# A change to a kernel

A Trainium2 kernel in raw Bass for eight cores. Each change is traced through the code before it is run; then its result is given, and at the end why.

## The inputs

From the reference program:

~~~python
kernel_name = 'mk_adj_resnorm_d1_adj_r2_4d41e1'
_drawn_inputs = setup_inputs
def setup_inputs(seed: int=0):
    np.random.seed(seed)
    _w = jnp.asarray
    def _rec_inputs():
        import jax
        import jax.numpy as jnp
        _gk = jax.random.key(seed)
        x = -0.003407 + 1.001 * jax.random.normal(jax.random.fold_in(_gk, 1), (64, 128, 64), jnp.float32)
        _w = (1.0 + jnp.arange(128, dtype=jnp.float32)) ** (-0.5)
        _w = _w / _w.mean()
        _pij = jnp.clip(0.125 * _w[:, None] * _w[None, :], 0.0, 1.0)
        _a = jax.random.uniform(jax.random.fold_in(_gk, 2), (64, 128, 128)) < _pij
        _a = jnp.logical_or(_a, jnp.swapaxes(_a, -1, -2))
        _a = jnp.logical_or(_a, jnp.eye(128, dtype=bool))
        _af = _a.astype(jnp.float32)
        _af = _af * jax.random.uniform(jax.random.fold_in(_gk, 3), (64, 128, 128), jnp.float32, 0.05, 0.999994)
        adj = _af
        return (x, adj)
    x, adj = _rec_inputs()
    def _L0_gnn_setup():
        import jax, jax.numpy as jnp
        import numpy as np
        B, N, F_IN, H = (4, 256, 64, 128)
        key = jax.random.key(seed)
        ks = jax.random.split(key, 14)
        s = lambda fan_in: 1.0 / np.sqrt(fan_in)
        inp = {'x': jax.random.normal(ks[0], (B, N, F_IN), dtype=jnp.float32), 'adj': jax.random.uniform(ks[1], (B, N, N), dtype=jnp.float32), 'skip_conn': 0, 'W_e1': jax.random.uniform(ks[2], (2 * F_IN, H), minval=-s(2 * F_IN), maxval=s(2 * F_IN)), 'b_e1': jax.random.uniform(ks[3], (H,), minval=-s(2 * F_IN), maxval=s(2 * F_IN)), 'W_e2': jax.random.uniform(ks[4], (H, H), minval=-s(H), maxval=s(H)), 'b_e2': jax.random.uniform(ks[5], (H,), minval=-s(H), maxval=s(H)), 'W_n1': jax.random.uniform(ks[6], (H, H), minval=-s(H), maxval=s(H)), 'b_n1': jax.random.uniform(ks[7], (H,), minval=-s(H), maxval=s(H)), 'W_n2': jax.random.uniform(ks[8], (H, H), minval=-s(H), maxval=s(H)), 'b_n2': jax.random.uniform(ks[9], (H,), minval=-s(H), maxval=s(H)), 'W_out': jax.random.uniform(ks[10], (F_IN + H, F_IN), minval=-s(F_IN + H), maxval=s(F_IN + H)), 'b_out': jax.random.uniform(ks[11], (F_IN + H,), minval=-s(F_IN + H), maxval=s(F_IN + H))[:F_IN]}
        return inp
    _L0_gnn_all = _L0_gnn_setup()
    _L0_gnn_in = {k: v for k, v in _L0_gnn_all.items() if k in ('W_e1', 'b_e1', 'W_e2', 'b_e2', 'W_n1', 'b_n1', 'W_n2', 'b_n2', 'W_out', 'b_out')}
    del _L0_gnn_all
    return {'x': x, 'adj': adj, 'L0_gnn_W_e1': _L0_gnn_in['W_e1'], 'L0_gnn_b_e1': _L0_gnn_in['b_e1'], 'L0_gnn_W_e2': _L0_gnn_in['W_e2'], 'L0_gnn_b_e2': _L0_gnn_in['b_e2'], 'L0_gnn_W_n1': _L0_gnn_in['W_n1'], 'L0_gnn_b_n1': _L0_gnn_in['b_n1'], 'L0_gnn_W_n2': _L0_gnn_in['W_n2'], 'L0_gnn_b_n2': _L0_gnn_in['b_n2'], 'L0_gnn_W_out': _L0_gnn_in['W_out'], 'L0_gnn_b_out': _L0_gnn_in['b_out']}
def setup_inputs(seed=0):
    import zlib
    import numpy as np
    out = dict(_drawn_inputs(seed))
    spreads = {}
    factors = {'L0_gnn_b_e1': 4.353, 'L0_gnn_b_n1': 8.0, 'L0_gnn_b_n2': 3.846}
    for name, (base, spread) in spreads.items():
        noise = np.random.default_rng([zlib.crc32(name.encode()), seed]).standard_normal(out[name].shape)
        drawn = base * np.exp(spread * noise) if base else spread * noise
        out[name] = jnp.asarray(drawn.astype(out[name].dtype))
    for name, factor in factors.items():
        out[name] = (out[name] * factor).astype(out[name].dtype)
    return out
~~~

## The kernel

This version passes the check below. Lines that stand in the diff are not repeated here, as marked.

~~~python
from contextlib import ExitStack
import concourse.bass as bass
from concourse import mybir
ALU = mybir.AluOpType
ACT = mybir.ActivationFunctionType
F32 = mybir.dt.float32
BF16 = mybir.dt.bfloat16
CORES = 8
TJ = 8
BANK = 512
Z_RING = 3
Y_RING = 5
P_RING = 3
A_RING = 6
CHUNK = 4
# ... lines 16 to 27 stand in the diff
    PAIRS = TILES // 2
    ALL = TILES * B
# ... lines 30 to 35 stand in the diff
        def ps(name, shape):
            return ctx.enter_context(nc.psum_tensor(name, shape, F32))
        def sem(name):
            return ctx.enter_context(nc.semaphore(name))
        first_pack = sb("first_pack", [F + 1, 2 * H + N])
        w_v, w_u = first_pack[:, 0:H], first_pack[:, H:2 * H]
        first_x = first_pack[:, 2 * H:2 * H + N]
        w_e2_sb = sb("w_e2_sb", [H, H])
        w_n1_sb = sb("w_n1_sb", [H, H])
        w_n2_sb = sb("w_n2_sb", [H, H])
        w_out_x = sb("w_out_x", [F + 1, F])
        w_out_h = sb("w_out_h", [H, F])
        eye_sb = sb("eye_sb", [F, F])
        b_e2_sb = sb("b_e2_sb", [H, 1])
        neg_b_e2 = sb("neg_b_e2", [H, 1])
        b_n1_sb = sb("b_n1_sb", [H, 1])
        b_n2_sb = sb("b_n2_sb", [H, 1])
        b_wide = sb("b_wide", [H, N])
        b_rows = sb("b_rows", [N, H])
        mean_x = sb("mean_x", [F + 1, 1])
        mean_h = sb("mean_h", [H, 1])
        spare_x = sb("spare_x", [F + 1, F])
        spare_h = sb("spare_h", [H, F])
# ... lines 59 to 87 stand in the diff
        x_in = sem("x_in")
        adj_nat_in = sem("adj_nat_in")
        ones_set = sem("ones_set")
        neg_b_set = sem("neg_b_set")
        root_in_set = sem("root_in_set")
        zeros_set = sem("zeros_set")
        eps_set = sem("eps_set")
        first_adj_in = [sem(f"first_adj_in_{t}") for t in range(CHUNK)]
        adj_in = [sem(f"adj_in_{s}") for s in range(A_RING)]
        vu_done = sem("vu_done")
        vu_saved = sem("vu_saved")
        first_y_dve = sem("first_y_dve")
        first_y_act = sem("first_y_act")
        y_sum = sem("y_sum")
        y_ready = sem("y_ready")
# ... lines 103 to 108 stand in the diff
        b_wide_set = sem("b_wide_set")
        rows_mm = sem("rows_mm")
        rows_set = sem("rows_set")
        node_mm = sem("node_mm")
        node_act = sem("node_act")
        squared = sem("squared")
        root_done = sem("root_done")
# ... lines 116 to 132 stand in the diff
            def adj_chunk(c):
                if c >= A_RING:
                    sp.wait_ge(z_free, freed((c - A_RING) * CHUNK + CHUNK - 1, 1))
                b, q = divmod(c, TILES // CHUNK)
# ... lines 137 to 171 stand in the diff
                        pool.wait_ge(z_ready, 4 * (pair - Y_RING + 1))
# ... lines 173 to 182 stand in the diff
        @block.scalar
# ... lines 184 to 195 stand in the diff
                slot = y_ring[:, pair % Y_RING, lo:, :]
                nc.scalar.activation(slot, slot, ACT.Relu).then_inc(y_ready, 1)
            def sum_wide(tile):
                b, t = divmod(tile, TILES)
# ... lines 200 to 210 stand in the diff
                act.wait_ge(node_weights_in, DMA * len(node_weights))
                nc.scalar.activation(spare_h[:], w_out_h[:], ACT.Copy, scale=-1.0 / F, accum_out=mean_h[:]
                                     ).then_inc(means_done, 1)
                act.wait_ge(eye_added, 1)
                nc.scalar.activation(spare_x[:], w_out_x[:], ACT.Copy, scale=-1.0 / F, accum_out=mean_x[:]
                                     ).then_inc(means_done, 1)
                act.wait_ge(means_done, 2)
                nc.scalar.activation(w_out_h[:], w_out_h[:], ACT.Identity, bias=mean_h[:]
                                     ).then_inc(out_weights_set, 1)
                nc.scalar.activation(w_out_x[:], w_out_x[:], ACT.Identity, bias=mean_x[:]
# ... lines 221 to 286 stand in the diff
                if c == 0:
                    dve.wait_ge(first_adj_in[tile], DMA)
                elif tile % CHUNK == 0:
                    dve.wait_ge(adj_in[c % A_RING], DMA * (c // A_RING + (c % A_RING != 0)))
            def adj_of(tile):
                return adj_wide[:, tile // CHUNK % A_RING, tile % CHUNK]
            def narrow_half(tile, half):
                b, t = divmod(tile, TILES)
                dve.wait_ge(z_ready, 2 * tile + half + 1)
                for n in range(half * HALF, (half + 1) * HALF):
                    j = t * TJ + n
# ... lines 298 to 333 stand in the diff
                    tile = TILES * b + t
                    adj_landed(tile)
                    for half in range(2):
                        if not wide(tile):
                            narrow_half(tile, half)
# ... lines 339 to 366 stand in the diff
                    pe.wait_ge(z_free, freed(tile - Z_RING, half))
                at = tile % 2 * TJ + half * HALF
                y = y_ring[:, tile // 2 % Y_RING, at:at + HALF, :].rearrange("p j i -> p (j i)")
                z = z_ps[:, tile % Z_RING, half * HALF:(half + 1) * HALF, :].rearrange("p j i -> p (j i)")
                nc.tensor.matmul(z, w_e2_sb[:], y, start=True, stop=True).then_inc(z_ready, 1)
# ... lines 372 to 402 stand in the diff
                                 start=True, stop=True)
            pe.wait_ge(edge_weights_in, DMA * len(edge_weights))
            for b in range(B):
# ... lines 406 to 419 stand in the diff
    import concourse.bacc as bacc
    from concourse.bass_utils import run_bass_kernel_spmd
    def laid(a):
        return np.ascontiguousarray(a)
    def column(a):
        return laid(np.asarray(a).reshape(-1, 1))
    def row(a):
        return laid(np.asarray(a).reshape(1, -1))
    x, adj = np.asarray(x), np.asarray(adj)
    x_t, adj_t, adj_n = x.transpose(2, 0, 1), adj.transpose(0, 2, 1), adj.transpose(1, 0, 2)
    w_e1, hidden = np.asarray(L0_gnn_W_e1), np.asarray(L0_gnn_W_e2).shape[0]
    for_v = np.concatenate([w_e1[x.shape[2]:], np.zeros((1, hidden), w_e1.dtype)])
    for_u = np.concatenate([w_e1[:x.shape[2]], row(L0_gnn_b_e1)])
    ones = np.ones((1, x.shape[1]), x.dtype)
    weights = {
        "w_e2": laid(L0_gnn_W_e2), "b_e2": column(L0_gnn_b_e2),
        "w_n1": laid(L0_gnn_W_n1), "b_n1": column(L0_gnn_b_n1),
        "w_n2": laid(L0_gnn_W_n2), "b_n2": column(L0_gnn_b_n2),
        "w_out": laid(L0_gnn_W_out), "b_out": row(L0_gnn_b_out), "eye": np.eye(x.shape[2], dtype=x.dtype),
    }
    per_core = x.shape[0] // CORES
    in_maps = []
    for core in range(CORES):
# ... lines 443 to 450 stand in the diff
    out = nc.dram_tensor("out", (per_core,) + x.shape[1:], F32, kind="ExternalOutput").ap()
    build_gnn(nc, *args, out)
    result = run_bass_kernel_spmd(nc, in_maps, core_ids=list(range(CORES)))
    return np.concatenate([core["out"] for core in result.results], axis=0)
~~~

## The check

Each version is built for the chip and then run in the instruction-level simulator with its race detector on. The run must end, and the outputs must be finite and agree with the reference within bounds. A version can fail by a data race, a semaphore race, a deadlock, NaN or inf, wrong values, a read of memory that it has not written, or a refusal by the build. The simulator fills memory that was never written with NaN and refuses most reads of bytes that still belong to an earlier tile. The race detector takes semaphore waits and drains, with what follows from them, as order. Queue order serves between TensorE's matmuls and transposes, except in the row-tile case below; on another engine it does not order a compute instruction's write after an earlier compute instruction's read, whatever the distance. It also counts as data races, when nothing orders them, two engines on one PSUM bank and 32-partition quadrant, reads included; two matmuls from different row tiles of one tiling mode into one bank and quadrant; and two Pool instructions in which different Q7 cores both read or both write the same 16 partitions, the cores being counted from each operand's start partition. A wait on an engine's compute instruction covers its earlier compute instructions. Most reads of SBUF or PSUM bytes last written under another tensor's name are refused, padding included.

## Change 1, to the kernel above

~~~diff
--- before.py
+++ after.py
@@ -16,12 +16,16 @@
 FIRST_Y = 3
 WARM_UP = 4
 WIDE = (2, 4, 6, 10, 12, 14)
+LAST_WIDE = (2, 4, 6, 9, 11, 13)
 DMA = 16
 LN_EPS = 1e-5
-PE_UV, PE_ROWS, PE_NODE = 1, 9, (4, 8, 13)
-ACT_UV, ACT_PREP, ACT_ROWS, ACT_NODE, ACT_ROOT = 1, 2, 6, (2, 5), 7
-DVE_NORM = (0, 1, 2, 3, 4)
-def build_gnn(nc, x_t, adj_t, adj_n, pack, w_e2, b_e2, w_n1, b_n1, w_n2, b_n2, w_out, b_out, eye, out):
+GROUPS = ((0, 1), (2, 3), (4, 5), (6,), (7,))
+UV_PARTS = ((1, 5), (5, 8))
+PE_UV, PE_ROWS, PE_NODE = ((0, 8), (1, 10)), (1, 6), (4, 7, 11)
+ACT_UV, ACT_PREP, ACT_ROWS, ACT_NODE, ACT_ROOT = ((0, 5), (1, 6)), (1, 1), (1, 4), (2, 4), 6
+DVE_NORM = (25, 26, 27, 29, 30)
+def build_gnn(nc, x_t, adj_t, adj_n, adj_first, pack, w_e2, b_e2, w_n1, b_n1, w_n2, b_n2, w_out, b_out,
+              eye, out):
     F, B, N = x_t.shape
     H = w_e2.shape[0]
     TILES = N // TJ
@@ -30,6 +34,7 @@
     CHUNKS = ALL // CHUNK
     HALF = BANK // N
     assert N == 128 and H == 128 and TJ == 2 * HALF
+    assert sum(GROUPS, ()) == tuple(range(B)) and all(len(g) <= 2 for g in GROUPS)
     with ExitStack() as ctx:
         def sb(name, shape, dt=F32):
             return ctx.enter_context(nc.sbuf_tensor(name, shape, dt))
@@ -59,29 +64,30 @@
         x_ones = sb("x_ones", [F + 1, B, N])
         adj_nat = sb("adj_nat", [N, B, N])
         adj_wide = sb("adj_wide", [H, A_RING, CHUNK, TJ, N])
-        vu = sb("vu", [H, 2, 2, N])
+        vu = sb("vu", [H, 2, B, N])
         y_ring = sb("y_ring", [H, Y_RING, 2 * TJ, N])
         prod = sb("prod", [H, P_RING, TJ, N])
-        agg = sb("agg", [H, 2, N])
-        node1 = sb("node1", [H, N])
-        node2 = sb("node2", [H, N])
+        agg = sb("agg", [H, B, N])
+        node1 = sb("node1", [H, 2 * N])
+        node2 = sb("node2", [H, 2 * N])
         squares = sb("squares", [N, F])
-        total = sb("total", [N, 1])
-        var4 = sb("var4", [N, 1])
-        inv2 = sb("inv2", [N, 1])
-        std = sb("std", [N, 1])
-        rstd = sb("rstd", [N, 1])
+        total = sb("total", [N, 2])
+        var4 = sb("var4", [N, 2])
+        inv2 = sb("inv2", [N, 2])
+        std = sb("std", [N, 2])
+        rstd = sb("rstd", [N, 2])
         quarter_eps = sb("quarter_eps", [N, 1])
-        y_out = sb("y_out", [N, 2, F])
+        y_out = sb("y_out", [N, 2, 2, F])
         root_in = sb("root_in", [N, 1])
         zeros = sb("zeros", [H, BANK], BF16)
         z_ps = ps("z_ps", [H, Z_RING, TJ, N])
-        vu_bank = ps("vu_bank", [H, BANK])
-        vu_ps = vu_bank[:, 0:2 * N]
+        act_bank = ps("act_bank", [H, BANK])
+        first_vu = act_bank[:, 0:2 * N]
+        wide_sums = act_bank[:, 2 * N:3 * N].rearrange("p (s t n) -> p s t n", s=2, n=TJ)
         node_bank = ps("node_bank", [H, BANK])
-        node_ps = node_bank[:, 0:N]
-        dev_ps = node_bank[:, N:N + F]
-        std2 = node_bank[:, N + F:N + F + 1]
+        node_ps = node_bank[:, 0:2 * N]
+        dev_ps = node_bank[:, 2 * N:2 * N + 2 * F]
+        std2 = node_bank[:, 2 * N + 2 * F:2 * N + 2 * F + 2]
         first_pack_in = sem("first_pack_in")
         edge_weights_in = sem("edge_weights_in")
         node_weights_in = sem("node_weights_in")
@@ -103,6 +109,7 @@
         z_ready = sem("z_ready")
         z_free = sem("z_free")
         wide_summed = sem("wide_summed")
+        wide_saved = sem("wide_saved")
         eye_added = sem("eye_added")
         means_done = sem("means_done")
         out_weights_set = sem("out_weights_set")
@@ -116,17 +123,21 @@
         norm_step = sem("norm_step")
         stored = [sem(f"stored_{s}") for s in range(2)]
         NORM = len(DVE_NORM)
+        LAST = len(GROUPS) - 1
         edge_weights = ((w_e2_sb[:], w_e2), (b_e2_sb[:], b_e2))
         node_weights = ((w_n1_sb[:], w_n1), (w_n2_sb[:], w_n2), (w_out_x[0:F], w_out[0:F]),
                         (w_out_x[F:F + 1], b_out), (w_out_h[:], w_out[F:F + H]), (b_n1_sb[:], b_n1),
                         (b_n2_sb[:], b_n2), (eye_sb[:], eye))
+        ends = {group[-1] + 1: g for g, group in enumerate(GROUPS)}
         def wide(tile):
-            return tile % TILES in WIDE
+            return tile % TILES in (LAST_WIDE if tile // TILES == B - 1 else WIDE)
         def wides(tile):
             return sum(wide(n) for n in range(tile + 1))
         def freed(tile, half):
             before = sum(1 if wide(n) else 2 for n in range(tile))
             return before + (1 if wide(tile) else half + 1)
+        def vu_saves(b):
+            return 1 if b == 0 else 3 if b < UV_PARTS[1][0] else 5
         block = ctx.enter_context(nc.Block())
         @block.sync
         def _(sp):
@@ -137,35 +148,38 @@
                 src = adj_t[b, q * CHUNK * TJ:(q + 1) * CHUNK * TJ, :].rearrange("j i -> (j i)")
                 sp.dma_start(adj_wide[:, c % A_RING].rearrange("p t j i -> p (t j i)"),
                              src.partition_broadcast(H)).then_inc(adj_in[c % A_RING], DMA)
-            def store(b):
-                sp.wait_ge(norm_step, NORM * (b + 1))
-                sp.dma_start(out[b], y_out[:, b % 2, :]).then_inc(stored[b % 2], DMA)
+            def store(g):
+                first, size = GROUPS[g][0], len(GROUPS[g])
+                sp.wait_ge(norm_step, NORM * (g + 1))
+                sp.dma_start(out[first:first + size].rearrange("b n f -> n b f"), y_out[:, g % 2, 0:size, :]
+                             ).then_inc(stored[g % 2], DMA)
             sp.dma_start(first_pack[:], pack).then_inc(first_pack_in, DMA)
             for dst, src in edge_weights:
                 sp.dma_start(dst, src).then_inc(edge_weights_in, DMA)
             for t in range(CHUNK):
-                src = adj_t[0, t * TJ:(t + 1) * TJ, :].rearrange("j i -> (j i)")
-                sp.dma_start(adj_wide[:, 0, t].rearrange("p j i -> p (j i)"), src.partition_broadcast(H)
+                sp.dma_start(adj_wide[:, 0, t].rearrange("p j i -> p (j i)"), adj_first[t]
                              ).then_inc(first_adj_in[t], DMA)
-                if t == 1:
-                    sp.dma_start(x_ones[0:F], x_t).then_inc(x_in, DMA)
             adj_chunk(1)
+            sp.dma_start(x_ones[0:F], x_t).then_inc(x_in, DMA)
+            adj_chunk(2)
             for dst, src in node_weights:
                 sp.dma_start(dst, src).then_inc(node_weights_in, DMA)
+            adj_chunk(3)
             sp.dma_start(adj_nat[:], adj_n).then_inc(adj_nat_in, DMA)
-            for c in range(2, CHUNKS):
+            for c in range(4, CHUNKS):
                 adj_chunk(c)
-                b, q = divmod(c, TILES // CHUNK)
-                if q == TILES // CHUNK - 1 and b >= 3:
-                    store(b - 3)
-            for b in range(B - 3, B):
-                store(b)
-            for s in range(2):
-                sp.wait_ge(stored[s], DMA * (B // 2))
+                if c == 19:
+                    store(0)
+                if c == 27:
+                    store(1)
+            for g in range(2, LAST + 1):
+                store(g)
+            sp.wait_ge(stored[0], DMA * (LAST // 2 + 1))
+            sp.wait_ge(stored[1], DMA * ((LAST + 1) // 2))
         @block.gpsimd
         def _(pool):
             for b in range(B):
-                pool.wait_ge(vu_saved, b + 1)
+                pool.wait_ge(vu_saved, vu_saves(b))
                 for p in range(PAIRS):
                     pair = PAIRS * b + p
                     if pair >= Y_RING:
@@ -173,10 +187,10 @@
                     lo, at = max(0, FIRST_Y - 2 * pair) * TJ, p * 2 * TJ
                     if lo >= 2 * TJ:
                         continue
-                    v = vu[:, b % 2, 0, :].unsqueeze(1).broadcast_to([H, 2 * TJ - lo, N])
-                    u = vu[:, b % 2, 1, at + lo:at + 2 * TJ].unsqueeze(2).broadcast_to([H, 2 * TJ - lo, N])
+                    v = vu[:, 0, b, :].unsqueeze(1).broadcast_to([H, 2 * TJ - lo, N])
+                    u = vu[:, 1, b, at + lo:at + 2 * TJ].unsqueeze(2).broadcast_to([H, 2 * TJ - lo, N])
                     nc.gpsimd.tensor_tensor(y_ring[:, pair % Y_RING, lo:, :], v, u, ALU.add).then_inc(y_sum, 1)
-                    if pair == 4:
+                    if pair == PAIRS + 1:
                         pool.wait_ge(node_weights_in, DMA * len(node_weights))
                         nc.gpsimd.tensor_tensor(w_out_x[0:F], w_out_x[0:F], eye_sb[:], ALU.add
                                                 ).then_inc(eye_added, 1)
@@ -184,12 +198,15 @@
         def _(act):
             act.wait_ge(root_in_set, 1)
             nc.scalar.activation(root_in[:], root_in[:], ACT.Sqrt)
-            def save_vu(b):
-                act.wait_ge(vu_done, b + 1)
-                if b >= 2:
-                    act.wait_ge(y_sum, PAIRS * (b - 1) - FIRST_Y // 2)
-                nc.scalar.activation(vu[:, b % 2].rearrange("p s i -> p (s i)"), vu_ps, ACT.Copy
+            def save_first_vu():
+                act.wait_ge(vu_done, 1)
+                nc.scalar.activation(vu[:, :, 0, :], first_vu.rearrange("p (s i) -> p s i", s=2), ACT.Copy
                                      ).then_inc(vu_saved, 1)
+            def save_vu(part, side):
+                lo, hi = UV_PARTS[part]
+                act.wait_ge(vu_done, 2 + 2 * part + side)
+                nc.scalar.activation(vu[:, side, lo:hi, :].rearrange("p b i -> p (b i)"),
+                                     node_bank[:, 0:(hi - lo) * N], ACT.Copy).then_inc(vu_saved, 1)
             def relu_y(pair):
                 act.wait_ge(y_sum, pair + 1 - FIRST_Y // 2)
                 lo = max(0, FIRST_Y - 2 * pair) * TJ
@@ -200,11 +217,18 @@
                 act.wait_ge(z_free, freed(tile, 1))
                 for n in range(TJ):
                     p = prod[:, (wides(tile) - 1) % P_RING, n, :]
-                    ins = nc.scalar.activation(p, p, ACT.Copy,
-                                               accum_out=agg[:, b % 2, t * TJ + n:t * TJ + n + 1])
+                    if b == B - 1:
+                        to = agg[:, b, t * TJ + n:t * TJ + n + 1]
+                    else:
+                        to = wide_sums[:, b % 2, WIDE.index(t), n:n + 1]
+                    ins = nc.scalar.activation(p, p, ACT.Copy, accum_out=to)
                 ins.then_inc(wide_summed, 1)
+            def save_wide(b):
+                act.wait_ge(wide_summed, wides(TILES * (b + 1) - 1))
+                to = agg[:, b, :].rearrange("p (a t n) -> p a t n", a=2, n=2 * TJ)[:, :, 1:4, 0:TJ]
+                nc.scalar.activation(to, wide_sums[:, b % 2, 0:len(WIDE), :].rearrange(
+                    "p (a t) n -> p a t n", a=2), ACT.Copy).then_inc(wide_saved, 1)
             def prepare():
-                act.wait_ge(edge_weights_in, DMA * len(edge_weights))
                 act.wait_ge(zeros_set, 1)
                 nc.scalar.activation(b_wide[:], zeros[:, 0:N], ACT.Identity, bias=b_e2_sb[:]
                                      ).then_inc(b_wide_set, 1)
@@ -221,66 +245,74 @@
                                      ).then_inc(out_weights_set, 1)
             def save_rows():
                 act.wait_ge(rows_mm, 1)
-                nc.scalar.activation(b_rows[:], node_ps, ACT.Copy).then_inc(rows_set, 1)
-            def node_relu(b, layer):
+                nc.scalar.activation(b_rows[:], node_ps[:, 0:N], ACT.Copy).then_inc(rows_set, 1)
+            def node_relu(g, layer):
                 dst, bias = ((node1, b_n1_sb), (node2, b_n2_sb))[layer]
-                act.wait_ge(node_mm, 3 * b + layer + 1)
-                nc.scalar.activation(dst[:], node_ps, ACT.Relu, bias=bias[:]).then_inc(node_act, 1)
-            def root(b):
-                act.wait_ge(node_mm, 3 * b + 3)
-                if b:
-                    act.wait_ge(norm_step, NORM * b)
-                nc.scalar.activation(squares[:], dev_ps, ACT.Square, accum_out=total[:]).then_inc(squared, 1)
-                act.wait_ge(squared, b + 1)
+                cols = len(GROUPS[g]) * N
+                act.wait_ge(node_mm, 3 * g + layer + 1)
+                nc.scalar.activation(dst[:, 0:cols], node_ps[:, 0:cols], ACT.Relu, bias=bias[:]
+                                     ).then_inc(node_act, 1)
+            def root(g):
+                size = len(GROUPS[g])
+                act.wait_ge(node_mm, 3 * g + 3)
+                if g:
+                    act.wait_ge(norm_step, NORM * g)
+                for k in range(size):
+                    ins = nc.scalar.activation(squares[:], dev_ps[:, k * F:(k + 1) * F], ACT.Square,
+                                               accum_out=total[:, k:k + 1])
+                ins.then_inc(squared, 1)
+                act.wait_ge(squared, g + 1)
                 act.wait_ge(eps_set, 1)
-                nc.scalar.activation(std2, total[:], ACT.Sqrt, bias=quarter_eps[:], scale=0.25 / F
-                                     ).then_inc(root_done, 1)
-            save_vu(0)
+                nc.scalar.activation(std2[:, 0:size], total[:, 0:size], ACT.Sqrt, bias=quarter_eps[:],
+                                     scale=0.25 / F).then_inc(root_done, 1)
+            save_first_vu()
             act.wait_ge(vu_saved, 1)
-            for tile in range(1, FIRST_Y, 2):
+            for tile in range(1, FIRST_Y):
                 for n in range(TJ):
                     ins = nc.scalar.activation(y_ring[:, tile // 2, tile % 2 * TJ + n, :], vu[:, 0, 0, :],
-                                               ACT.Relu, bias=vu[:, 0, 1, tile * TJ + n:tile * TJ + n + 1])
+                                               ACT.Relu, bias=vu[:, 1, 0, tile * TJ + n:tile * TJ + n + 1])
                     if n % HALF == HALF - 1:
                         ins.then_inc(first_y_act, 1)
+            act.wait_ge(edge_weights_in, DMA * len(edge_weights))
             relu_y(FIRST_Y // 2)
             for b in range(B):
                 for p in range(PAIRS):
                     pair = PAIRS * b + p
                     if pair + 2 < PAIRS * B:
                         relu_y(pair + 2)
+                    if b and p == 0:
+                        save_wide(b - 1)
+                    if b in ends and p in ACT_NODE:
+                        node_relu(ends[b], ACT_NODE.index(p))
+                    if b in ends and p == ACT_ROOT:
+                        root(ends[b])
+                    for part, (at_b, at_p) in enumerate(ACT_UV):
+                        if b == at_b and p in (at_p, at_p + 1):
+                            save_vu(part, p - at_p)
+                    if (b, p) == ACT_PREP:
+                        prepare()
+                    if (b, p) == ACT_ROWS:
+                        save_rows()
                     for tile in (2 * pair, 2 * pair + 1):
                         if wide(tile):
                             sum_wide(tile)
-                    if p == ACT_UV and b + 1 < B:
-                        save_vu(b + 1)
-                    if b == 0 and p == ACT_PREP:
-                        prepare()
-                    if b == 0 and p == ACT_ROWS:
-                        save_rows()
-                    if b and p in ACT_NODE:
-                        node_relu(b - 1, ACT_NODE.index(p))
-                    if b and p == ACT_ROOT:
-                        root(b - 1)
-            node_relu(B - 1, 0)
-            node_relu(B - 1, 1)
-            root(B - 1)
+            node_relu(LAST, 0)
+            node_relu(LAST, 1)
+            root(LAST)
         @block.vector
         def _(dve):
             nc.vector.memset(root_in[:], 1.0).then_inc(root_in_set, 1)
             nc.vector.memset(zeros[:], 0.0).then_inc(zeros_set, 1)
             nc.vector.memset(x_ones[F:F + 1].rearrange("p b n -> p (b n)"), 1.0).then_inc(ones_set, 1)
             nc.vector.memset(quarter_eps[:], 0.25 * LN_EPS).then_inc(eps_set, 1)
-            dve.wait_ge(vu_saved, 1)
-            for tile in range(0, FIRST_Y, 2):
-                for n in range(TJ):
-                    ins = nc.vector.tensor_scalar(y_ring[:, tile // 2, tile % 2 * TJ + n, :], vu_ps[:, 0:N],
-                                                  vu[:, 0, 1, tile * TJ + n:tile * TJ + n + 1], 0.0,
-                                                  ALU.add, ALU.max)
-                    if n % HALF == HALF - 1:
-                        ins.then_inc(first_y_dve, 1)
             dve.wait_ge(edge_weights_in, DMA * len(edge_weights))
             nc.vector.tensor_scalar(neg_b_e2[:], b_e2_sb[:], -1.0, None, ALU.mult).then_inc(neg_b_set, 1)
+            dve.wait_ge(vu_saved, 1)
+            for n in range(TJ):
+                ins = nc.vector.tensor_scalar(y_ring[:, 0, n, :], first_vu[:, 0:N], vu[:, 1, 0, n:n + 1], 0.0,
+                                              ALU.add, ALU.max)
+                if n % HALF == HALF - 1:
+                    ins.then_inc(first_y_dve, 1)
             dve.wait_ge(neg_b_set, 1)
             def adj_landed(tile):
                 c = tile // CHUNK
@@ -298,36 +330,40 @@
                     e = z_ps[:, tile % Z_RING, n, :]
                     ins = nc.vector.scalar_tensor_tensor(
                         out=e, in0=e, scalar=neg_b_e2[:], in1=adj_of(tile)[:, n, :], op0=ALU.max,
-                        op1=ALU.mult, accum_out=agg[:, b % 2, j:j + 1])
+                        op1=ALU.mult, accum_out=agg[:, b, j:j + 1])
                 ins.then_inc(z_free, 1)
             def wide_whole(tile):
                 dve.wait_ge(z_ready, 2 * tile + 2)
                 if wides(tile) > P_RING:
                     dve.wait_ge(wide_summed, wides(tile) - P_RING)
-                ins = nc.vector.scalar_tensor_tensor(
+                nc.vector.scalar_tensor_tensor(
                     out=prod[:, (wides(tile) - 1) % P_RING], in0=z_ps[:, tile % Z_RING], scalar=neg_b_e2[:],
-                    in1=adj_of(tile), op0=ALU.max, op1=ALU.mult)
-                ins.then_inc(z_free, 1)
-            def norm(b, step):
+                    in1=adj_of(tile), op0=ALU.max, op1=ALU.mult).then_inc(z_free, 1)
+            def norm(g, step):
+                size = len(GROUPS[g])
                 if step == 0:
-                    dve.wait_ge(squared, b + 1)
-                    ins = nc.vector.tensor_scalar(var4[:], total[:], 0.25 / F, 0.25 * LN_EPS, ALU.mult,
-                                                  ALU.add)
+                    dve.wait_ge(squared, g + 1)
+                    ins = nc.vector.tensor_scalar(var4[:, 0:size], total[:, 0:size], 0.25 / F, 0.25 * LN_EPS,
+                                                  ALU.mult, ALU.add)
                 if step == 1:
-                    dve.wait_ge(root_done, b + 1)
-                    ins = nc.vector.reciprocal(inv2[:], std2)
+                    dve.wait_ge(root_done, g + 1)
+                    ins = nc.vector.reciprocal(inv2[:, 0:size], std2[:, 0:size])
                 if step == 2:
-                    dve.wait_ge(norm_step, NORM * b + 2)
-                    ins = nc.vector.scalar_tensor_tensor(out=std[:], in0=var4[:], scalar=inv2[:], in1=std2,
-                                                         op0=ALU.mult, op1=ALU.add)
+                    dve.wait_ge(norm_step, NORM * g + 2)
+                    for k in range(size):
+                        ins = nc.vector.scalar_tensor_tensor(
+                            out=std[:, k:k + 1], in0=var4[:, k:k + 1], scalar=inv2[:, k:k + 1],
+                            in1=std2[:, k:k + 1], op0=ALU.mult, op1=ALU.add)
                 if step == 3:
-                    dve.wait_ge(norm_step, NORM * b + 3)
-                    ins = nc.vector.reciprocal(rstd[:], std[:])
+                    dve.wait_ge(norm_step, NORM * g + 3)
+                    ins = nc.vector.reciprocal(rstd[:, 0:size], std[:, 0:size])
                 if step == 4:
-                    dve.wait_ge(norm_step, NORM * b + 4)
-                    if b >= 2:
-                        dve.wait_ge(stored[b % 2], DMA * (b // 2))
-                    ins = nc.vector.tensor_scalar(y_out[:, b % 2, :], dev_ps, rstd[:], None, ALU.mult)
+                    dve.wait_ge(norm_step, NORM * g + 4)
+                    if g >= 2:
+                        dve.wait_ge(stored[g % 2], DMA * (g // 2))
+                    for k in range(size):
+                        ins = nc.vector.tensor_scalar(y_out[:, g % 2, k, :], dev_ps[:, k * F:(k + 1) * F],
+                                                      rstd[:, k:k + 1], None, ALU.mult)
                 ins.then_inc(norm_step, 1)
             for b in range(B):
                 for t in range(TILES):
@@ -339,28 +375,33 @@
                         elif half == 1:
                             wide_whole(tile)
                         for step, at in enumerate(DVE_NORM):
-                            if b >= 2 and at == 2 * t + half:
-                                norm(b - 2, step)
-            for b in (B - 2, B - 1):
-                for step in range(NORM):
-                    norm(b, step)
+                            if b in ends and at == 2 * t + half:
+                                norm(ends[b], step)
+            for step in range(NORM):
+                norm(LAST, step)
         @block.tensor
         def _(pe):
-            def vu_products(b):
-                if b == 0:
-                    pe.wait_ge(first_pack_in, DMA)
-                if b == 1:
-                    pe.wait_ge(first_y_dve, (FIRST_Y + 1) // 2 * 2)
+            def first_vu_products():
+                pe.wait_ge(first_pack_in, DMA)
+                nc.tensor.matmul(first_vu[:, 0:N], w_v, first_x, start=True, stop=True)
+                nc.tensor.matmul(first_vu[:, N:2 * N], w_u, first_x, start=True, stop=True).then_inc(vu_done, 1)
+            def vu_products(part, side):
+                lo, hi = UV_PARTS[part]
+                if part == 0 and side == 0:
                     pe.wait_ge(x_in, DMA)
                     pe.wait_ge(ones_set, 1)
-                if b:
-                    pe.wait_ge(vu_saved, b)
-                nodes = x_ones[:, b, :] if b else first_x
-                nc.tensor.matmul(vu_ps[:, 0:N], w_v, nodes, start=True, stop=True)
-                nc.tensor.matmul(vu_ps[:, N:2 * N], w_u, nodes, start=True, stop=True).then_inc(vu_done, 1)
+                elif side == 0:
+                    pe.wait_ge(rows_set, 1)
+                else:
+                    pe.wait_ge(vu_saved, 2 + 2 * part)
+                nc.tensor.matmul(node_bank[:, 0:(hi - lo) * N], w_u if side else w_v,
+                                 x_ones[:, lo:hi, :].rearrange("p b n -> p (b n)"), start=True, stop=True
+                                 ).then_inc(vu_done, 1)
             def z_half(tile, half):
-                if tile < FIRST_Y:
-                    pe.wait_ge(first_y_act if tile % 2 else first_y_dve, tile // 2 * 2 + half + 1)
+                if tile == 0:
+                    pe.wait_ge(first_y_dve, half + 1)
+                elif tile < FIRST_Y:
+                    pe.wait_ge(first_y_act, 2 * (tile - 1) + half + 1)
                 elif half == 0 and (tile % 2 == 0 or tile == FIRST_Y):
                     pe.wait_ge(y_ready, tile // 2 + 1 - FIRST_Y // 2)
                 if tile >= Z_RING:
@@ -372,31 +413,43 @@
             def bias_rows():
                 pe.wait_ge(node_weights_in, DMA * len(node_weights))
                 pe.wait_ge(b_wide_set, 1)
-                nc.tensor.matmul(node_ps, b_wide[:], w_n1_sb[:], start=True, stop=True).then_inc(rows_mm, 1)
-            def node_product(b, layer):
+                pe.wait_ge(vu_saved, 3)
+                nc.tensor.matmul(node_ps[:, 0:N], b_wide[:], w_n1_sb[:], start=True, stop=True
+                                 ).then_inc(rows_mm, 1)
+            def node_product(g, layer):
+                first, size = GROUPS[g][0], len(GROUPS[g])
+                cols = size * N
                 if layer == 0:
-                    if b == 0:
-                        pe.wait_ge(rows_set, 1)
+                    if g == 0:
+                        pe.wait_ge(vu_saved, 5)
                         pe.wait_ge(adj_nat_in, DMA)
-                    if b >= 1:
-                        pe.wait_ge(norm_step, NORM * b)
-                    nc.tensor.matmul(node_ps, b_rows[:], adj_nat[:, b, :], start=True, stop=False)
-                    pe.wait_ge(z_free, freed(TILES * (b + 1) - 1, 1))
-                    pe.wait_ge(wide_summed, wides(TILES * (b + 1) - 1))
-                    nc.tensor.matmul(node_ps, w_n1_sb[:], agg[:, b % 2], start=False, stop=True
-                                     ).then_inc(node_mm, 1)
+                    else:
+                        pe.wait_ge(norm_step, NORM * g)
+                    nc.tensor.matmul(node_ps[:, 0:cols], b_rows[:],
+                                     adj_nat[:, first:first + size, :].rearrange("p b n -> p (b n)"),
+                                     start=True, stop=False)
+                    pe.wait_ge(z_free, freed(TILES * (GROUPS[g][-1] + 1) - 1, 1))
+                    if g == LAST:
+                        pe.wait_ge(wide_summed, wides(ALL - 1))
+                    else:
+                        pe.wait_ge(wide_saved, GROUPS[g][-1] + 1)
+                    nc.tensor.matmul(node_ps[:, 0:cols], w_n1_sb[:],
+                                     agg[:, first:first + size, :].rearrange("p b n -> p (b n)"),
+                                     start=False, stop=True).then_inc(node_mm, 1)
                 if layer == 1:
-                    pe.wait_ge(node_act, 2 * b + 1)
-                    nc.tensor.matmul(node_ps, w_n2_sb[:], node1[:], start=True, stop=True
+                    pe.wait_ge(node_act, 2 * g + 1)
+                    nc.tensor.matmul(node_ps[:, 0:cols], w_n2_sb[:], node1[:, 0:cols], start=True, stop=True
                                      ).then_inc(node_mm, 1)
                 if layer == 2:
-                    if b == 0:
+                    if g == 0:
                         pe.wait_ge(out_weights_set, 2)
-                    pe.wait_ge(node_act, 2 * b + 2)
-                    nc.tensor.matmul(dev_ps, x_ones[:, b, :], w_out_x[:], start=True, stop=False)
-                    nc.tensor.matmul(dev_ps, node2[:], w_out_h[:], start=False, stop=True
-                                     ).then_inc(node_mm, 1)
-            vu_products(0)
+                    pe.wait_ge(node_act, 2 * g + 2)
+                    for k, b in enumerate(GROUPS[g]):
+                        dev = dev_ps[:, k * F:(k + 1) * F]
+                        nc.tensor.matmul(dev, x_ones[:, b, :], w_out_x[:], start=True, stop=False)
+                        mm = nc.tensor.matmul(dev, node2[:, k * N:(k + 1) * N], w_out_h[:], start=False, stop=True)
+                    mm.then_inc(node_mm, 1)
+            first_vu_products()
             pe.wait_ge(zeros_set, 1)
             for _ in range(WARM_UP):
                 nc.tensor.matmul(z_ps[:, 0, 0:HALF, :].rearrange("p j i -> p (j i)"), zeros[:, 0:H], zeros[:],
@@ -406,14 +459,15 @@
                 for t in range(TILES):
                     for half in range(2):
                         z_half(TILES * b + t, half)
-                    if t == PE_UV and b + 1 < B:
-                        vu_products(b + 1)
-                    if b == 0 and t == PE_ROWS:
+                    for part, (at_b, at_t) in enumerate(PE_UV):
+                        if b == at_b and t in (at_t, at_t + 2):
+                            vu_products(part, (t - at_t) // 2)
+                    if (b, t) == PE_ROWS:
                         bias_rows()
-                    if b and t in PE_NODE:
-                        node_product(b - 1, PE_NODE.index(t))
+                    if b in ends and t in PE_NODE:
+                        node_product(ends[b], PE_NODE.index(t))
             for layer in range(3):
-                node_product(B - 1, layer)
+                node_product(LAST, layer)
 def kernel(x, adj, L0_gnn_W_e1, L0_gnn_b_e1, L0_gnn_W_e2, L0_gnn_b_e2, L0_gnn_W_n1, L0_gnn_b_n1,
            L0_gnn_W_n2, L0_gnn_b_n2, L0_gnn_W_out, L0_gnn_b_out):
     import numpy as np
@@ -443,8 +497,10 @@
         mine = slice(core * per_core, (core + 1) * per_core)
         first_x = np.concatenate([x_t[:, core * per_core], ones])
         pack = np.concatenate([for_v, for_u, first_x], axis=1)
+        first_rows = adj_t[core * per_core, 0:CHUNK * TJ].reshape(CHUNK, 1, -1)
+        adj_first = np.broadcast_to(first_rows, (CHUNK, hidden, first_rows.shape[2]))
         in_maps.append({"x_t": laid(x_t[:, mine]), "adj_t": laid(adj_t[mine]), "adj_n": laid(adj_n[:, mine]),
-                        "pack": laid(pack), **weights})
+                        "adj_first": laid(adj_first), "pack": laid(pack), **weights})
     nc = bacc.Bacc("TRN2", target_bir_lowering=False, num_devices=1)
     args = [nc.dram_tensor(name, a.shape, mybir.dt.from_np(a.dtype), kind="ExternalInput").ap()
             for name, a in in_maps[0].items()]
~~~

### Trace

1. The hunks, in order.
- Constants: `LAST_WIDE`, `GROUPS`, `UV_PARTS` are new; the `PE_*`, `ACT_*` and `DVE_NORM` positions move; `adj_first` is a new input.
- Buffers: `vu` becomes [H,2,B,N], `agg` [H,B,N], `node1`/`node2` two graphs wide, statistics [N,2], `y_out` [N,2,2,F]. `act_bank` holds `first_vu` and `wide_sums`; `node_bank` holds `node_ps`, `dev_ps`, `std2` and, by turns, the batched vu products.
- Semaphore `wide_saved`; helpers `ends`, `wide`, `vu_saves`.
- Sync: load order, per-group stores, final `stored` waits.
- Pool: waits `vu_saved` by `vu_saves(b)`; the eye addition moves to pair 9.
- Act: `save_first_vu`, `save_vu(part, side)`, `save_wide`, grouped node work, a reordered main loop.
- Vector: first y for tile 0 only; grouped norm.
- Tensor: batched vu products, grouped node products.
- Host: builds `adj_first`.

2. Space. `z_ps` is 3 × 8 × 128 × 4 = 12 KiB per partition, six banks; `act_bank` and `node_bank` make eight, which is all of PSUM. `node_bank` uses columns up to 256 + 128 + 2 = 386 of 512. In SBUF `vu` grows by 6 KiB and `agg` by 3 KiB, next to `adj_wide` at 96 KiB and `y_ring` at 40 KiB. The growth is small.

3. Do the new views have consistent shapes? `wide_sums` is 128 columns as s=2, t=8, n=8, and six t entries are used. In `save_wide`, `agg` splits as a=2, t=4, n=16, and `[1:4, 0:8]` picks tiles 2, 4, 6, 10, 12, 14, which is `WIDE`. The source is (a t)=6, n=8. They match. The accumulator output to PSUM is fp32, the 4-byte write that the Trainium skill's PSUM page allows ScalarE.

4. Is `act_bank` touched by two engines at once? PE writes `first_vu`; Act reads it after `vu_done` 1; Vector reads it after `vu_saved` 1. The next Act access is `sum_wide(2)`, behind `act.wait_ge(z_free, freed(tile, 1))` = 2 + 2 + 1 = 5. Vector makes that increment after its `first_vu` reads in queue, and a wait covers the engine's earlier instructions. The bank has one owner at a time.

5. First y tiles. Act now makes tiles 1 and 2, with `first_y_act` reaching 4. PE waits `2 * (tile - 1) + half + 1`, so 1, 2 for tile 1 and 3, 4 for tile 2. Vector makes tile 0 with two increments of `first_y_dve`. Pool's pair 0 has lo = 24, which is at least 16, so it is skipped; pair 1 has lo = 8 and writes tile 3 only. The counts agree, and `y_sum` equals the highest pair finished.

6. PE and Act around vu part 0. PE issues side 0 after z tile 8 (`vu_done` 2) and side 1 after tile 10 (`vu_done` 3), the latter behind `pe.wait_ge(vu_saved, 2 + 2 * part)` = 2. Act runs `save_vu(0, 0)` at b=0, p=5, waiting for `vu_done` 2, and brings `vu_saved` to 2. Before it stands `relu_y(7)`, which needs `y_sum` 7. Pool pair 7 waits `z_ready` 4·3 = 12, met after z tiles 0 to 5. Act therefore passes p=5: `sum_wide(10)` needs z tile 10, which PE issues ahead of its side 1.

7. Where does the third `vu_saved` come from, and who needs it? Increments on Act are `save_first_vu` (1), `save_vu(0, 0)` at p=5 (2), and `save_vu(0, 1)` at p=6 (3), through `if b == at_b and p in (at_p, at_p + 1)` with `ACT_UV[0]` = (0, 5). Pool enters b=1 with `pool.wait_ge(vu_saved, vu_saves(b))`; `vu_saves(1)` is 3, because 1 < `UV_PARTS[1][0]` = 5. So Pool makes no sum of pair 8 before `save_vu(0, 1)` completes.

8. What does Act do first at b=0, p=6? The loop body opens with `if pair + 2 < PAIRS * B: relu_y(pair + 2)`. PAIRS is 16 // 2 = 8 and pair is 6, so this is `relu_y(8)`. It waits `act.wait_ge(y_sum, pair + 1 - FIRST_Y // 2)` = 8 + 1 − 1 = 8. Pool's b=0 loop yields pairs 1 to 7, seven increments. The eighth is pair 8, the first of b=1.

9. Act's queue is strict FIFO, so the `save_vu(0, 1)` behind `relu_y(8)` cannot start. Act waits for `y_sum` 8; Pool, the only engine incrementing `y_sum`, waits for `vu_saved` 3; Act, the only engine incrementing `vu_saved`, would do so only after that wait. Could another instruction break it? The printed lines show no other increment of either semaphore. The earlier version saved batch 1 at p=1 (`ACT_UV` = 1), well ahead of pair 8; at p=6 the look-ahead of two pairs crosses into the next graph first. The cycle closes on every schedule.

10. The other engines at that point: PE runs out at the z wait for `y_ready` or `z_free`, Vector at `z_ready` or `wide_summed`, Sync on `z_free`. All stop behind Act.

11. Remaining places. Part 1 is saved at b=1, p=6 and 7, while Pool first needs `vu_saved` 5 at b=5; that position is harmless. `node_bank` order reads side 1 → `vu_saved` 3 → `bias_rows` → `rows_set` → part 1 → `vu_saved` 5 → group 0, each link with a wait. Pool's eye addition precedes pair 10 while `prepare` at pair 9 waits `eye_added`; Act's preceding `relu_y(11)` comes after it in Pool order. No access before the stop was found without an ordering wait.

12. Weighing. The cycle of steps 7 to 9 involves only wait values and queue order, and is met before the first graph is finished. No earlier race, illegal operand or unwritten read was found. The forecast is that this version stops with Act waiting on `y_sum` 8 and Pool waiting on `vu_saved` 3.

Verdict before the run: it deadlocks (chance of passing: 3 in 100).

### Result

The version deadlocked.

~~~text
DeadlockException: Deadlock detected!
simulate(): machine quiescent with 30 timeline(s) still parked — deadlock:
  core 0 I-1081: parked on SemWait { wait: SyncWait { sync_type: semaphore, id: 126, ant_name: Some("z_ready"), wait_mode: sem_ge_imm, wait_value: Some(33), wait_reg: None }, receive_overhead_ns: 7 }
  core 0 I-152: parked on SemWait { wait: SyncWait { sync_type: semaphore, id: 121, ant_name: Some("vu_saved"), wait_mode: sem_ge_imm, wait_value: Some(3), wait_reg: None }, receive_overhead_ns: 8 }
  core 0 I-2080: parked on SemWait { wait: SyncWait { sync_type: semaphore, id: 125, ant_name: Some("y_ready"), wait_mode: sem_ge_imm, wait_value: Some(8), wait_reg: None }, receive_overhead_ns: 12 }
[cut]
~~~

## Trying a fix

Steps 7 to 9 found it. Pool's I-152 is parked on `vu_saved` 3, owed by `save_vu(0, 1)` behind `relu_y(8)`. PE's I-2080 wants `y_ready` 8 for tile 16, Vector's I-1081 `z_ready` 33. `ACT_UV[0]` must save both sides by p=5.

~~~diff
--- before.py
+++ after.py
@@ -23,5 +23,5 @@
 UV_PARTS = ((1, 5), (5, 8))
 PE_UV, PE_ROWS, PE_NODE = ((0, 8), (1, 10)), (1, 6), (4, 7, 11)
-ACT_UV, ACT_PREP, ACT_ROWS, ACT_NODE, ACT_ROOT = ((0, 5), (1, 6)), (1, 1), (1, 4), (2, 4), 6
+ACT_UV, ACT_PREP, ACT_ROWS, ACT_NODE, ACT_ROOT = ((0, 4), (1, 6)), (1, 1), (1, 4), (2, 4), 6
 DVE_NORM = (25, 26, 27, 29, 30)
 def build_gnn(nc, x_t, adj_t, adj_n, adj_first, pack, w_e2, b_e2, w_n1, b_n1, w_n2, b_n2, w_out, b_out,
~~~

Side 0 is saved at p=4 after z tile 8, side 1 at p=5 after z tile 10. Those tiles need only `relu_y(4)` and `relu_y(5)`, issued at p=2 and p=3. `vu_saved` 3 then precedes `relu_y(8)`. Counts and space stay unchanged. Later node, norm and store waits recount without a cycle; a race hidden behind the stop is the remaining risk. Chance of passing: 88 in 100.

The patched version failed with a data race.

~~~text
RaceCondition: Single-core race (core 0)
WRITE(squares) without proper synchronization with prior op WRITE(squares) which is Activation instruction #185, but this WRITE is only synchronized with Activation instructions through #174.
Prior Instruction I-516 : ACT Activation wait:S[node_mm]>=3 out=[dt.float32@squares_set:[[64, 128], [1, 64]], dt.float32@total_set:[[2, 128], [1, 1]]] in=[dt.float32@node_bank_set+256:[[512, 128], [1, 64]], 0, 1, 0] func=ActivationFunctionType.Square 
Current Instruction I-517 : ACT Activation out=[dt.float32@squares_set:[[64, 128], [1, 64]], dt.float32@total_set+1:[[2, 128], [1, 1]]] in=[dt.float32@node_bank_set+320:[[512, 128], [1, 64]], 0, 1, 0] func=ActivationFunctionType.Square  update:S[squared]++1
~~~

### A second try, on top of the first

The first fault is gone: Act reached `root(0)` in graph 2, and a race that the deadlock hid now shows. I-516, behind `node_mm` 3, and I-517, which adds 1 to `squared`, are the two passes of `for k in range(size)`. They read `node_bank` at 256 and 320 and write `total` columns 0 and 1, yet both write all 64 columns of `squares`. Act's known progress ends at #174, short of #185, because `act.wait_ge(squared, g + 1)` follows the loop. Change 1's loop kept the one-graph buffer. The repair has to separate the writes or order them. A slice for each k keeps the single `squared` increment and its counts; a wait between passes would change them. The next group is ordered by that wait. The norm's loops already write separate columns.

~~~diff
--- before.py
+++ after.py
@@ -71,5 +71,5 @@
         node1 = sb("node1", [H, 2 * N])
         node2 = sb("node2", [H, 2 * N])
-        squares = sb("squares", [N, F])
+        squares = sb("squares", [N, 2 * F])
         total = sb("total", [N, 2])
         var4 = sb("var4", [N, 2])
@@ -259,5 +259,5 @@
                     act.wait_ge(norm_step, NORM * g)
                 for k in range(size):
-                    ins = nc.scalar.activation(squares[:], dev_ps[:, k * F:(k + 1) * F], ACT.Square,
+                    ins = nc.scalar.activation(squares[:, k * F:(k + 1) * F], dev_ps[:, k * F:(k + 1) * F], ACT.Square,
                                                accum_out=total[:, k:k + 1])
                 ins.then_inc(squared, 1)
~~~

The two Square outputs become columns 0 to 63 and 64 to 127, so I-517 no longer meets I-516's bytes. `squares` grows by 256 bytes per partition, and no semaphore count moves. `total`, `std`, `y_out` and `wide_sums` recount as disjoint or ordered by waits. The norm, the stores and the one-graph groups have not run yet, so a further hidden fault there is the main risk. Chance of passing: 86 in 100.

The patched version passed the check.

It removes both faults: the first run, with the `ACT_UV` hunk alone, got past the deadlock; the `squares` hunk ran only together with it. No printed line reads `squares`; the norm uses only `total`, whose columns were already separate. The outputs therefore do not depend on which pass wrote `squares` last, and the second hunk meets the check's demand rather than mending a wrong value. The check was not run on a chip. Given up: one loop iteration of Act's slack behind PE's products, and 256 bytes per partition. "a wait between passes would change them" holds for a wait on `squared`; a new semaphore would leave its counts alone.

## Why change 1 failed

A look-ahead wait in an in-order queue must not stand before the increment that its supplier needs; the code's wait values and the Trainium skill's strict FIFO for ScalarE give this. The Trainium skill's page "Debugging Trainium Hangs" lists unsatisfiable semaphore waits as a cause, so a chip would hang too (not run). `ACT_UV` = 1 had kept the save ahead.

The check also wants two writes of the same bytes ordered, and change 1's two passes wrote the same `squares` columns with no wait between them; formerly each `root` wrote `squares` once, then waited on `squared`.

The trace in hindsight. The forecast was right, and steps 7 to 9 decided it. One side count is false: step 2 says "`node_bank` uses columns up to 256 + 128 + 2 = 386 of 512", but part 0 of the vu products writes `node_bank[:, 0:(hi - lo) * N]`, 4 · 128 = 512 columns, the whole bank. It still fits, so nothing turned on it.

Step 10 left open where PE and Vector stop; the message settles it. For Sync the code agrees with step 10: with Vector held at tile 16, `adj_chunk(10)` waits on `z_free` for tile 19.

The trace searched for races only up to the stop, so it did not reach the one on `squares` in graph 2. Step 1 lists the statistics widened to [N,2]; `squares`, which the same loop writes, was not widened. The patched version gives each pass its own columns.

To carry over. When a change moves a producer later in an engine's in-order queue, check each look-ahead wait placed before it there: if the engine that must satisfy that wait first needs the moved producer, the two deadlock.
